# A change to a kernel

A Trainium2 kernel in raw Bass. Each change is traced through the code before it is run; then its result is given, and at the end why.

## The inputs

From the reference program:

~~~python
kernel_name = 'mk_gnn_resnorm_d2_gnn_r8_460da1'
~~~

The reference program's inputs, by name, type and shape:

~~~text
x: float32 [12500, 64]
src: int32 [400000]
dst: int32 [400000]
edge_attr_3: float32 [400000, 3]
L0_gnn_g: float32 [64, 192]
L0_gnn_mu: float32 [3, 3]
L0_gnn_sigma: float32 [3, 3]
L0_gnn_root_w: float32 [64, 64]
L0_gnn_bias: float32 [64]
L1_gnn_W_self1: float32 [64, 64]
L1_gnn_W_neigh1: float32 [64, 64]
L1_gnn_b1: float32 [64]
L1_gnn_W_self2: float32 [64, 64]
L1_gnn_W_neigh2: float32 [64, 64]
L1_gnn_b2: float32 [64]
~~~

## The kernel

This version passes the check below. Parts that the changes do not touch are left out, as marked.

~~~python
from contextlib import ExitStack
import concourse.bass as bass
from concourse import mybir
F32 = mybir.dt.float32
I32 = mybir.dt.int32
F16 = mybir.dt.float16
BF16 = mybir.dt.bfloat16
ALU = mybir.AluOpType
ACT = mybir.ActivationFunctionType
AX_X = mybir.AxisListType.X
P = 128
D = 64
K = 3
A = 3
LN_EPS = 1e-5
SIGMA_EPS = 1e-14
NT = 98
KB = 32
W = 4
JW = P // W
NU = JW // 2
RU = 4
U = 4
CB = KB // U
HB = NT // 2
HP = NT + 1
GW = NT * W
CW = HP * W
NW = NT * JW
AW = K * D + 1
TW = 3 * D
PK = 4096
DT = 2
T4 = 16
TM = 48
AT1, AT2 = 40, 104
LP = AT2 + 8
RE = 13896
ROWS = (1, 2, 1, 0)
RB = sum(ROWS)
T_WIN, T_B0, T_CHUNK, T_TILES, T_XT = 0, 11, 12, 12 + U, 12 + U + U // 2
PO = 256
T_X = T_XT + 1
TW_ = T_X + 2 * JW + 2
LW = JW // 2
BIG = float(1 << 23)
PIECES = 14
PARTS = ((0, 26), (26, 24), (50, 24), (74, 24))
def gnn_kernel(nc, x, src, dst, attr, g, mu, sigma, root_w, bias, w_self1, w_neigh1, b1,
               w_self2, w_neigh2, b2, out):
    N = x.shape[0]
    E = src.shape[0]
    NB = NT * KB
    GE = KB * P
    FULL = E // GE
    REST = E - FULL * GE
    LAST = N - (NT - 1) * P
    EVEN = FULL // 16 * 16
    PAD = NT * P - 1
    assert FULL == NT - 1 and 0 < REST < GE and REST % P == 0 and 0 < LAST < P and PAD >= N
    count = [nc.dram_tensor(f"count{k}", [3, n, P, NT, P], BF16).ap() for k, (_, n) in enumerate(PARTS)]
    idx_d = nc.dram_tensor("idx_d", [P, NB], I32).ap()
    cols_d = nc.dram_tensor("cols_d", [4, P, NB], F32).ap()
    tab_d = nc.dram_tensor("tab_d", [NT, TW_], I32).ap()
    win_d = nc.dram_tensor("win_d", [NT, JW], I32).ap()
    with ExitStack() as ctx:
        def sb(name, shape, dt=F32):
            return ctx.enter_context(nc.sbuf_tensor(name, shape, dt))
        def sem(name):
            return ctx.enter_context(nc.semaphore(name))
# ... lines 71 to 143 left out
        tab = sb("tab", [1, 2 * TW_], I32)
# ... lines 145 to 186 left out
        both, behind2, merged_i, parts_i, parts = sca, bmx, winw, wi, wf
        win_p = bmn
        pw = [ctx.enter_context(nc.psum_tensor(f"pw{i}", [P, 2, 512], F32)) for i in range(4)]
# ... lines 190 to 207 left out
        a_mrg = sem("a_mrg")
# ... lines 209 to 219 left out
        s_tick = [sem(f"s_tick{k}") for k in range(5)]
        a_idx = [sem(f"a_idx{s}") for s in range(2)]
        a_col = sem("a_col")
        a_g = [[sem(f"a_g{s}{u}") for u in range(U)] for s in range(2)]
# ... lines 224 to 269 left out
        FIELDS = 5
        nats = [src_nat, dst_nat] + [w_nat[:, k, :] for k in range(K)]
        stages = [src_st, dst_col] + [wst[:, k, :] for k in range(K)]
        QUADS = KB // 4
        def evacuate(eng, n, done):
            f, q = divmod(n, QUADS)
            eng.wait_ge(s_tr, n + 1)
            o = stages[f].rearrange("p (g k) -> p k g", k=KB)[:, 4 * q:4 * q + 4, :]
            i = pb[n % 4][:, 0:4 * NT].rearrange("p (k g) -> p k g", k=4)
            (eng.copy if eng is nc.scalar else eng.tensor_copy)(o, i).then_inc(done, 1)
        def on_act(n):
            return n < 2 * QUADS or n % 2 == 1
        def done_act(n):
            return sum(on_act(m) for m in range(n + 1))
        def done_dve(n):
            return sum(not on_act(m) for m in range(n + 1))
        FIX = {n: f for f, n in enumerate(sorted({n for _, n in PARTS}))}
        assert len(FIX) == 2
        MU_DONE, ID_DONE, H_DONE = 1, 4, 7
        NORM = ((11, 0, 28), (18, 28, 56), (25, 56, 84), (27, 84, NT))
        def loaded(eng, row, lo, hi, names):
            return nc.values_load_multi_w_load_instructions(
                row, engines=[eng], min_val=lo, max_val=hi,
                skip_runtime_bounds_check_because="the tables hold counts of the shapes")[1]
        @block.sync
        def _(sp):
            sp.wait_ge(s_pad, 1)
            for flat, nat, name in ((src, src_nat, "src"), (dst, dst_nat, "dst")):
                sp.dma_start(nat[0:EVEN, :].bitcast(I32), flat[0:EVEN * GE].rearrange("(g e) -> g e", e=GE)).then_inc(s_load[name], 16)
                for q in range(EVEN, NT):
                    n = GE if q < FULL else REST
                    sp.dma_start(nat[q:q + 1, 0:n].bitcast(I32).rearrange("o (k e) -> o k e", e=P),
                                 flat[q * GE:q * GE + n].rearrange("(o k e) -> o k e", o=1, e=P)).then_inc(s_load[name], 16)
# ... lines 303 to 306 left out
            sp.wait_ge(s_src, 16)
            def load_idx(t, s):
                sp.dma_start(idx[:, s, :], idx_d[:, bass.ds(t * KB, KB)]).then_inc(a_idx[s], 16)
            def load_cols(t, s):
                sp.wait_ge(a_col, t * 32 + 1)
                sp.sem_inc(s_tick[4], 1)
                sp.dma_start(cols[:, s], cols_d.rearrange("f p b -> p f b")[:, :, bass.ds(t * KB, KB)]).then_inc(a_col, 16)
                sp.dma_start(tab[0:1, s * TW_:(s + 1) * TW_], tab_d[bass.ds(t, 1), :]).then_inc(a_col, 16)
            for s in range(2):
                load_idx(s, s)
            for k in range(K):
                sp.dma_start(w0[(k % 2) * D:(k % 2) * D + D, k // 2, :], g[:, k * D:(k + 1) * D]).then_inc(s_wt, 16)
# ... lines 319 to 323 left out
            sp.wait_ge(s_tabw, 1)
            sp.dma_start(tab_d, tabw[0:NT, :]).then_inc(s_tabs, 16)
            sp.dma_start(win_d, winw[0:NT, :]).then_inc(s_tabs, 16)
            for k in range(K):
                sp.wait_ge(s_eva, done_act((k + 3) * QUADS - 1))
                sp.wait_ge(s_evv, done_dve((k + 3) * QUADS - 1))
                sp.dma_start(cols_d[1 + k], wst[:, k, :]).then_inc(s_outw, 16)
            sp.wait_ge(s_outw, 16 * K)
            sp.wait_ge(s_out0, 16)
            sp.wait_ge(s_tabs, 32)
            sp.sem_inc(a_col, 1)
            for s in range(2):
                load_cols(s, s)
            for u in range(U):
                sp.wait_ge(a_g[0][u], 16 * CB)
            load_idx(2, 0)
            def after(part, t, s, last=False, rows=True):
                base = PARTS[part][0]
                if rows:
                    for u in range(U):
                        sp.wait_ge(a_g[1 - s][u], (t + base + s) * (8 * CB) + 16 * CB)
                        sp.sem_inc(s_tick[4], 1)
                    load_idx(t + (base + 3), 1 - s)
                sp.wait_ge(a_evac, t * NU + (base * NU + NU + 2))
                sp.sem_inc(s_tick[4], 1)
                sp.wait_ge(a_bnd, t + (base + 1))
                sp.sem_inc(s_tick[4], 1)
                sp.dma_start(tile_of(count[part][0], t), stage[:, s, None, 0:NT, :]).then_inc(a_st[s], 16)
                if not last:
                    sp.wait_ge(a_list, t + (base + 1))
                    sp.sem_inc(s_tick[4], 1)
                    load_cols(t + (base + 2), s)
            def tile_of(c, t):
                return c.rearrange("t p h n -> p t h n")[:, bass.ds(t, 1)]
            for s in range(2):
                sp.sem_inc(a_st[s], 1)
            for part, (base, n) in enumerate(PARTS):
                end = part == len(PARTS) - 1
                with sp.Fori(0, n // 2 - 2 * end, 1) as i:
                    for s in range(2):
                        after(part, i * 2 + s, s)
                if end:
                    after(part, n - 4, 0)
                    after(part, n - 3, 1, rows=False)
                    for s in range(2):
                        after(part, n - 2 + s, s, True, False)
            sp.wait_ge(e_clr, 1)
            sp.dma_start(x_all[:, 0:NT - 1, :], x[0:(NT - 1) * P, :].rearrange("(t p) d -> p t d", p=P)).then_inc(e_x, 16)
            sp.dma_start(x_all[0:LAST, NT - 1, :], x[(NT - 1) * P:N, :]).then_inc(e_x, 16)
            sp.wait_ge(s_cfg, 5)
            planes = sp.value_load(cfg[0:1, 2:3], min_val=1, max_val=3)
# ... lines 375 to 379 left out
            for part, (base, n) in enumerate(PARTS):
                sp.reg_mov(sent[part], 1)
                with sp.Fori(0, tiles[n], 1) as c:
                    v = nc.s_assert_within(sp.snap(c - tiles[n] + n, min_val=0, max_val=n - 1), 0, n - 1,
                                           skip_runtime_bounds_check_because="the last tiles of a part")
                    sp.dma_start(ftab[0:1, :], win_d[bass.ds(v + base, 1), :]).then_inc(f_tab, 16)
                    sp.wait_ge(f_dig, sp.snap(fixed, min_val=1, max_val=NT + 1))
# ... lines 387 to 402 left out
            def load_counts(part, t, s):
                with sp.Fori(0, planes, 1) as pl:
                    for h in range(2):
                        sp.wait_ge(d_fr[s][h], sp.snap(free[s], min_val=1, max_val=6 * NT))
                        sp.dma_start(ring[:, s, None, None, h * HB:(h + 1) * HB, :],
                                     count[part].rearrange("l t p h n -> p l t h n")[:, bass.ds(pl, 1), bass.ds(t, 1), h * HB:(h + 1) * HB, :]
                                     ).then_inc(d_ld[s][h], 16)
                    sp.reg_add(free[s], free[s], 1)
# ... lines 411 to 418 left out
        def _(pool):
            pool.iota(iota[:], [[1, P]], base=0, channel_multiplier=0, allow_small_or_imprecise_dtypes=True).then_inc(s_const, 1)
            pool.wait_ge(s_const, 1)
            pool.iota(pidx[:], [[1, 1]], base=0, channel_multiplier=1, allow_small_or_imprecise_dtypes=True).then_inc(s_const, 1)
            pool.wait_ge(s_const, 2)
            pool.iota(iperm[:], [[1, NT], [NT, W]], base=0, channel_multiplier=0, allow_small_or_imprecise_dtypes=True).then_inc(s_const, 1)
            pool.wait_ge(s_const, 3)
            pool.iota(tile128[:], [[P, NT]], base=0, channel_multiplier=0, allow_small_or_imprecise_dtypes=True).then_inc(s_const, 1)
            pool.wait_ge(s_const, 4)
            pool.iota(tile_g[:], [[-GW * JW, NT]], base=0, channel_multiplier=0, allow_small_or_imprecise_dtypes=True).then_inc(s_const, 1)
            pool.wait_ge(s_const, 5)
            pool.iota(win_g[:], [[-GW, JW]], base=0, channel_multiplier=0, allow_small_or_imprecise_dtypes=True).then_inc(s_const, 1)
            pool.wait_ge(s_v, H_DONE)
            pool.wait_ge(s_src, 16)
            pool.sem_inc(a_wg, 2 * U)
            pool.sem_inc(a_wgd, 2 * U)
            with pool.Fori(0, NT // 2, 1) as i:
                for s in range(2):
                    pool.wait_ge(a_idx[s], 16 * (i + 1))
                    for u in range(U):
                        pool.wait_ge(a_wg, 2 * U * i + (U * s + u + 1))
                        pool.sem_inc(s_tick[1], 1)
                        pool.wait_ge(a_wgd, 2 * U * i + (U * s + u + 1))
                        pool.sem_inc(s_tick[1], 1)
                        for b in range(CB):
                            pool.indirect_dma_start(
                                out=gath[:, s, u * CB + b, :], out_offset=None, in_=x,
                                in_offset=bass.IndirectOffsetOnAxis(ap=idx[:, s, u * CB + b:u * CB + b + 1], axis=0),
                            ).then_inc(a_g[s][u], 16)
        @block.scalar
        def _(act):
            act.dma_start(musig[:, 0, :], mu.rearrange("k a -> (k a)").partition_broadcast(P)).then_inc(s_pre, 16)
            act.dma_start(musig[:, 1, :], sigma.rearrange("k a -> (k a)").partition_broadcast(P)).then_inc(s_pre, 16)
            act.wait_ge(s_pad, 2)
            act.dma_start(attr_nat[0:EVEN], attr[0:EVEN * GE, :].rearrange("(g e) a -> g e a", e=GE)).then_inc(s_load["attr"], 16)
            for q in range(EVEN, NT):
                n = GE if q < FULL else REST
                act.dma_start(attr_nat[q:q + 1, 0:n, :].rearrange("o (k e) a -> o k (e a)", e=P),
                              attr[q * GE:q * GE + n, :].rearrange("(o k e) a -> o k (e a)", o=1, e=P)).then_inc(s_load["attr"], 16)
            for j, b in enumerate((bias, b1, b2)):
                act.dma_start(bias_t[:, j, :], b.partition_broadcast(P)).then_inc(s_wt, 16)
            for n in range(2 * QUADS):
                evacuate(act, n, s_eva)
            act.wait_ge(s_load["attr"], 16 * (NT - EVEN + 1))
            act.wait_ge(s_v, MU_DONE)
            for j in range(K * A):
                if j:
                    act.wait_ge(s_sq, 2 * j)
                act.activation(sq_nat, attr_nat[:, :, j % A], ACT.Square,
                               bias=consts[0:NT, 0, j:j + 1]).then_inc(s_sq, 1)
            act.wait_ge(s_sq, 2 * K * A)
            for k in range(K):
                act.activation(w_nat[:, k, :], w_nat[:, k, :], ACT.Exp).then_inc(s_nat[2 + k], 1)
            for n in range(2 * QUADS, FIELDS * QUADS):
                if on_act(n):
                    evacuate(act, n, s_eva)
            act.sem_inc(a_evac, 2)
            act.sem_inc(a_chunk, 2)
            def rows(s, u, v):
                for b in range(sum(ROWS[:v]), sum(ROWS[:v + 1])):
                    bb = u * CB + b
                    for k in range(K):
                        ins = act.activation(wgath[:, u % 2, b, k * D:(k + 1) * D], gath[:, s, bb, :], ACT.Copy,
                                             scale=cols[:, s, 1 + k, bb:bb + 1])
                    if b == RB - 1:
                        ins.then_inc(a_wg, 1)
            places = [act.alloc_register(f"place{k}") for k in range(T_B0)]
            def copied(t, s):
                act.wait_ge(a_mrg, t * 8 + (2 - 8 * TM))
                act.sem_inc(s_tick[2], 1)
                act.load(places, tab[0:1, s * TW_:s * TW_ + T_B0])
                for j in range(JW):
                    v = act.snap(places[T_WIN + j // 3], min_val=0, max_val=(1 << 24) - 1)
                    at = nc.s_assert_within(act.snap(v // PO ** (j % 3) % PO, min_val=0, max_val=AT2), 0, AT2,
                                            skip_runtime_bounds_check_because="the tables hold places of two columns")
                    ins = act.copy(both[:, :, j], gr[:, bass.ds(at, 2)])
                ins.then_inc(a_mrg, 1)
            def windows(i, s, last, merged=False):
                act.wait_ge(a_st[s], 16 * i + 1)
                act.sem_inc(s_tick[2], 1)
                for u in range(U):
                    ahead = u < U - 1 or not last
                    s2, u2 = (s, u + 1) if u < U - 1 else (1 - s, 0)
                    i2 = i if (u < U - 1 or s == 0) else i + 1
                    if ahead:
                        act.wait_ge(a_chunk, 2 * U * i + (U * s + u + 2))
                        act.sem_inc(s_tick[2], 1)
                        if u2 == 0:
                            act.wait_ge(a_col, 64 * i2 + (32 * s2 + 33))
                            act.sem_inc(s_tick[2], 1)
                        act.wait_ge(a_g[s2][u2], 16 * CB * (i2 + 1))
                        act.sem_inc(a_land, 1)
                    for jj in range(4):
                        j = 4 * u + jj
                        act.wait_ge(a_used, 2 * NU * i + (s * NU + j + RU + 1))
                        act.copy(stage[:, s, :, j * 2 * W:(j + 1) * 2 * W].rearrange("p h (w n) -> p w h n", w=2),
                                 pu[j % 3][:, :, 0:CW].rearrange("p w (h n) -> p w h n", n=W)).then_inc(a_evac, 1)
                        if ahead:
                            rows(s2, u2, jj)
                        if merged and j == NU - 4:
                            copied(i * 2 + (s + 1), 1 - s)
            act.wait_ge(a_ones, 1)
            act.wait_ge(a_col, 33)
            act.wait_ge(a_g[0][0], 16 * CB)
            act.sem_inc(a_land, 1)
            for v in range(4):
                rows(0, 0, v)
            with act.Fori(0, TM // 2 - 1, 1) as i:
                for s in range(2):
                    windows(i, s, False)
            windows(TM // 2 - 1, 0, False)
            windows(TM // 2 - 1, 1, False, True)
            with act.Fori(0, (NT - TM) // 2 - 1, 1) as i:
                for s in range(2):
                    windows(i + TM // 2, s, False, True)
            windows(NT // 2 - 1, 0, False, True)
            windows(NT // 2 - 1, 1, True)
            def deviation_of(b, lo, hi):
                act.wait_ge(e_st, b + 1)
                act.activation(stat[:, 2, lo:hi], stat[:, 1, lo:hi], ACT.Sqrt, bias=eps_t[:], scale=1.0 / D).then_inc(e_sd, 1)
            def rows_of(c):
                s, n = c % 2, min(4, NT - 4 * c)
                act.copy(cat0[:, s, 0:n, K * D:2 * P], x_all[:, 4 * c:4 * c + n, :]).then_inc(e_xc, 1)
            act.wait_ge(e_x, 32)
            act.wait_ge(f_done, 1)
            rows_of(0)
            rows_of(1)
            for c in range(25):
                s, n = c % 2, min(4, NT - 4 * c)
                act.wait_ge(e_tr, c + 1)
                if c >= 2:
                    act.wait_ge(e_mm, c - 1)
                for h in range(2):
                    ins = act.copy(catT0[:, s, h, 0:n, :], pb[2 * s + h][:, 0:n * P].rearrange("p (t q) -> p t q", q=P))
# ... lines 553 to 565 left out
            for n in range(2):
# ... lines 567 to 570 left out
                def transposed(t, s):
                    act.wait_ge(m["tr"], t + 3)
                    act.wait_ge(m["mm"], t + 1)
                    act.copy(catT[:, s, :], pb[2 + s][:, 0:P]).then_inc(m["ca"], 1)
                def deviation(t, s, last=False):
                    act.wait_ge(d_var, t + 1)
                    act.activation(sd, bag[:, 1:2], ACT.Sqrt, bias=eps_t[:], scale=1.0).then_inc(m["sd"], 1)
                    act.wait_ge(m["post"], t + 3)
                    if last:
                        act.dma_start(out[(NT - 1) * P:N, :], ot[0:LAST, s, :]).then_inc(m[f"out{s}"], 16)
                    else:
                        act.dma_start(out[bass.ds(t * P, P), :], ot[:, s, :]).then_inc(m[f"out{s}"], 16)
                transposed(0, 0)
# ... lines 584 to 591 left out
                if n:
                    deviation(NT - 1, 1, True)
        @block.tensor
        def _(pe):
            pe.wait_ge(s_v, ID_DONE)
            waits = {0: s_nat[0], 1: s_nat[1], 2: s_nat[2], 3: s_nat[3], 4: s_nat[4]}
            def field(f):
                pe.wait_ge(waits[f], 1)
                for q in range(QUADS):
                    n = f * QUADS + q
                    if n >= 4:
                        pe.wait_ge(s_eva, done_act(n - 4))
                        if done_dve(n - 4):
                            pe.wait_ge(s_evv, done_dve(n - 4))
                    for j in range(4):
                        t = pe.transpose(pb[n % 4][:, j * NT:(j + 1) * NT],
                                         nats[f][:, (4 * q + j) * P:(4 * q + j + 1) * P], ident[0:NT, 0:NT])
                    t.then_inc(s_tr, 1)
# ... lines 610 to 624 left out
            pe.wait_ge(s_pre_t, 1)
            pe.matmul(pb[5][0:NT, 0:2], tri[0:NT, :], top[0:NT, :], start=True, stop=True).then_inc(s_tile, 1)
            pe.wait_ge(s_same, 1)
            pe.matmul(pb[4][0:NT, 256:257], ones_t, same_p[:, 0:1], start=True, stop=True).then_inc(s_same, 1)
            for f in range(2, FIELDS):
                field(f)
# ... lines 631 to 636 left out
            for k in range(2):
                pe.matmul(sums[k][:, 0:AW], zero[:, 0:P], zero[:, 0:AW], start=True, stop=True).then_inc(a_comb[k], 1)
            oh = [pe.alloc_register(f"oh{k}") for k in range(2)]
            xr = pe.alloc_register("xr")
# ... lines 641 to 649 left out
            def part_of(word, c, size, top):
                v = pe.snap(word, min_val=0, max_val=(1 << 24) - 1)
                return pe.snap(v // size if c else v % size, min_val=1, max_val=top)
# ... lines 653 to 666 left out
            def rest(many):
                pe.wait_ge(x_add, pe.snap(xk, min_val=1, max_val=1 << 24))
                pairs(extra, many, lambda q: q % RU + RU, None)
                pe.reg_add(xk, xk, 1)
# ... lines 671 to 689 left out
            def evacuated(t, n):
                if n == 0:
                    pe.wait_ge(a_evac, t * NU + 2)
                elif n >= 3:
                    pe.wait_ge(a_evac, t * NU + n)
# ... lines 695 to 711 left out
            def next_of(t):
                return pe.snap((t + 1) % 2, min_val=0, max_val=1)
            def first_tile(t):
# ... lines 715 to 717 left out
                for u in range(U):
                    if u % 2 == 0:
                        pe.load(many_w, tab[0:1, bass.ds(s * TW_ + (T_X + u // 2 * LW), LW)])
                    for n in range(u * NU // U, (u + 1) * NU // U):
# ... lines 722 to 726 left out
                        pe.matmul(pu[n % 3][:, 1, 0:1], zero[:, 0:P], zero[:, 0:1], start=False, stop=False,
                                  skip_group_check=True).then_inc(a_used, 1)
                        if n % (NU // U) == 1:
                            chunk(t, s, u)
                pe.sem_inc(a_list, 1)
            def listed(s):
                with pe.Fori(0, pe.snap(xn, min_val=1, max_val=JW), 1) as e:
                    v = pe.snap(xw, min_val=JW, max_val=(1 << 24) - 1)
                    rest(pe.snap(v // JW, min_val=1, max_val=NB // 2))
                    pe.load([xw], tab[0:1, bass.ds(s * TW_ + e * 2 + (T_X + 2), 1)])
                pe.sem_inc(a_list, 1)
            def tile_counts(t, pairs_w, late=True):
                s = pe.snap(t % 2, min_val=0, max_val=1) if not isinstance(t, int) else t % 2
                for u in range(U):
# ... lines 741 to 763 left out
            pe.wait_ge(s_bound, 1)
            pe.matmul(pb[5][0:1, 0:P], bound[:, 0:1], ident[:], start=True, stop=True).then_inc(s_bound, 1)
            pe.wait_ge(s_cfg, 5)
            planes = pe.value_load(cfg[0:1, 2:3], min_val=1, max_val=3)
# ... lines 768 to 785 left out
            def turned(c):
                s, n = c % 2, min(4, NT - 4 * c)
                pe.wait_ge(e_cat, c + 1)
                pe.wait_ge(e_xc, c + 1)
                if c >= 2:
                    pe.wait_ge(e_ca, c - 1)
                for h in range(2):
                    for t in range(n):
                        ins = pe.transpose(pb[2 * s + h][:, t * P:(t + 1) * P], cat0[:, s, t, h * P:(h + 1) * P], ident[:])
                ins.then_inc(e_tr, 1)
            def weighted(c):
                s, n = c % 2, min(4, NT - 4 * c)
                pe.wait_ge(e_ca, c + 1)
                if c >= 2:
                    pe.wait_ge(e_z, c - 1)
                for t in range(n):
                    for h in range(2):
                        ins = pe.matmul(pb[6 + s][:, t * D:(t + 1) * D], catT0[:, s, h, t, :], w0[:, h, :],
                                        start=(h == 0), stop=(h == 1))
                ins.then_inc(e_mm, 1)
# ... lines 806 to 814 left out
            for n in range(2):
# ... lines 816 to 835 left out
                def turn(t, s):
                    pe.wait_ge(m["cat"], t + 1)
                    pe.wait_ge(m["ca"], t + 1)
                    pe.transpose(pb[2 + s][:, 0:P], cat[:, s, :], ident[:]).then_inc(m["tr"], 1)
                def apply(t, s):
                    pe.wait_ge(m["ca"], t + 3)
                    pe.wait_ge(m["post"], t + 1)
                    pe.matmul(pb[4 + s][:, 0:D], catT[:, s, :], weights[:], start=True, stop=True).then_inc(m["mm"], 1)
                dense(0, 0)
                dense(1, 1)
# ... lines 846 to 855 left out
        def _(dve):
            chain = [0]
            def link(ins):
                chain[0] += 1
                ins.then_inc(s_v, 1)
                dve.wait_ge(s_v, chain[0])
            V = nc.vector
# ... lines 863 to 910 left out
            link(V.tensor_scalar(hand[0:NT, 2:3], hand[0:NT, 0:1], float(AT1 - AT2), float(NB + AT2 - 2 * AT1), ALU.mult, ALU.add))
            def scan(a, b, size, rows):
                step = 1
                while step < size:
                    V.tensor_tensor(b[rows, 0, step:size], a[rows, 0, step:size], a[rows, 0, 0:size - step], ALU.max)
                    V.tensor_copy(b[rows, 0, 0:step], a[rows, 0, 0:step])
                    V.tensor_tensor(b[rows, 1, 0:size - step], a[rows, 1, 0:size - step], a[rows, 1, step:size], ALU.max)
                    link(V.tensor_copy(b[rows, 1, size - step:size], a[rows, 1, size - step:size]))
                    a, b = b, a
                    step *= 2
                return a
# ... lines 922 to 951 left out
            def gauss(j):
                k, a = divmod(j, A)
                dve.wait_ge(s_sq, 2 * j + 1)
                if a == 0:
                    V.tensor_scalar(w_nat[:, k, :], sq_nat, consts[0:NT, 3, j:j + 1], None, ALU.mult).then_inc(s_sq, 1)
                else:
                    V.scalar_tensor_tensor(w_nat[:, k, :], sq_nat, consts[0:NT, 3, j:j + 1], w_nat[:, k, :],
                                           ALU.mult, ALU.add).then_inc(s_sq, 1)
# ... lines 960 to 970 left out
            def running(a, b):
                step = 1
                while step < JW:
                    V.tensor_tensor(b[:, :, step:JW], a[:, :, step:JW], a[:, :, 0:JW - step], ALU.add)
                    link(V.tensor_copy(b[:, :, 0:step], a[:, :, 0:step]))
                    a, b = b, a
                    step *= 2
                return a
# ... lines 979 to 1070 left out
            def add_sums(k, side):
                done = dve.snap(cs[side], min_val=1, max_val=1 << 24)
                a = acc[:, bass.ds(dve.snap(prev[side], min_val=0, max_val=NT - 1), 1), :].rearrange("p t a -> p (t a)")
                dve.wait_ge(a_comb[side], done)
                dve.wait_ge(a_add, k)
                V.tensor_tensor(a, sums[side][:, 0:AW], a, ALU.add).then_inc(a_add, 1)
            def ones_of(r, b, base):
                one = isinstance(r, int)
                V.tensor_tensor(lo1h[:, r] if one else lo1h[:, bass.ds(r, 1)].rearrange("p o c b -> p (o c) b"), iota_2[:],
                                locol[:, bass.ds(b, 2)][:, None, :].broadcast_to([P, P, 2]), ALU.is_equal)
                for h in range(2):
                    out_c = comp[:, r, h, 0:GW] if one else comp[:, bass.ds(r, 1), h, 0:GW].rearrange("p o c -> p (o c)")
                    if isinstance(base, float):
                        ins = V.tensor_scalar(out_c, iperm[:], base, gcol[:, bass.ds(b + h, 1)], ALU.add, ALU.is_equal)
                    else:
                        ins = V.tensor_scalar(out_c, iperm[:], gcol[:, bass.ds(b + h, 1)], base, ALU.subtract, ALU.is_equal)
                return ins
            def ones_at(r, j, at, even):
                V.tensor_tensor(lo1h[:, r], iota_2[:], lr[:, None, bass.ds(even, 2)].broadcast_to([P, P, 2]), ALU.is_equal)
                for h in range(2):
                    ins = V.tensor_scalar(comp[:, r, h, 0:GW], iperm[:], float(GW * j), gr[:, bass.ds(at + h, 1)],
                                          ALU.add, ALU.is_equal)
                return ins
            def pairs_of(b0, many, base, free, slot):
                with dve.Fori(0, many, 1) as c:
                    q = dve.snap(xr, min_val=1, max_val=1 << 24)
                    r = slot(q)
                    dve.wait_ge(x_used, q + free)
                    b = nc.s_assert_within(b0 + c * 2, 0, NB, skip_runtime_bounds_check_because="b0 + 2 many <= NB + 1")
                    ones_of(r, b, base).then_inc(x_rdy, 1)
                    dve.reg_add(xr, xr, 1)
            def rest_of(b0, many, base):
                pairs_of(b0, many, base, RU, lambda q: q % RU + RU)
            def rest_used():
                dve.wait_ge(x_used, dve.snap(xr, min_val=1, max_val=1 << 24) + (2 * RU - 1))
            words = [dve.alloc_register(f"word{k}") for k in range(T_X + 2)]
            def part_of(word, c, size, low, top):
                v = dve.snap(word, min_val=0, max_val=(1 << 24) - 1)
                return dve.snap(v // size if c else v % size, min_val=low, max_val=top)
            def slot_of(t):
                return dve.snap(t % 2, min_val=0, max_val=1) if not isinstance(t, int) else t % 2
            def words_of(t, s):
                dve.wait_ge(a_col, t * 32 + 33)
                dve.sem_inc(s_tick[3], 1)
                dve.load(words, tab[0:1, bass.ds(s * TW_, T_X + 2)])
            def prepare(t, s, u):
                dve.wait_ge(a_land, U * t + (u + 1))
                dve.sem_inc(s_tick[3], 1)
                dve.wait_ge(a_chunk, U * t + (u + 1))
                dve.sem_inc(s_tick[3], 1)
                n, side = CB - RB, u % 2
                here = cols[:, bass.ds(s, 1), :, u * CB:(u + 1) * CB].rearrange("p o f b -> p (o f) b")
                V.tensor_tensor(wgath[:, side, RB:CB, 0:K * D].rearrange("p b (k d) -> p b k d", d=D),
                                gath[:, bass.ds(s, 1), u * CB + RB:(u + 1) * CB, :].rearrange("p o b d -> p (o b) d")[:, :, None, :]
                                .broadcast_to([P, n, K, D]),
                                here[:, 1:1 + K, RB:CB].rearrange("p k b -> p b k")[:, :, :, None].broadcast_to([P, n, K, D]),
                                ALU.mult).then_inc(a_wgd, 1)
                first = part_of(words[T_CHUNK + u], 0, P, 0, NT - 1)
                many = part_of(words[T_CHUNK + u], 1, P, 1, NT)
                with dve.Fori(0, many, 1) as c:
                    k = dve.snap(ck, min_val=1, max_val=1 << 24)
                    tile = nc.s_assert_within(first + c, 0, NT - 1,
                                              skip_runtime_bounds_check_because="first + many <= NT")
                    made = [dve.snap(cs[k], min_val=1, max_val=1 << 24) for k in range(2)]
                    for k2 in range(2):
                        dve.wait_ge(a_oh[k2], made[k2])
                    V.tensor_scalar(local[:], here[:, 0, :], tile128[:, bass.ds(tile, 1)], None, ALU.subtract).then_inc(a_loc, 1)
                    add_sums(k, side)
                    dve.wait_ge(a_loc, k)
                    V.tensor_tensor(onehot[:, side], iota[:, None, :].broadcast_to([P, CB, P]),
                                    local[:, :, None].broadcast_to([P, CB, P]),
                                    ALU.is_equal).then_inc(a_oh[side], 1)
                    dve.reg_mov(prev[side], tile)
                    dve.reg_add(cs[side], cs[side], 1)
                    dve.reg_add(ck, ck, 1)
            def tile_base(t):
                return tile_g[:, t:t + 1] if isinstance(t, int) else tile_g[:, bass.ds(t, 1)]
            def at_hand(t, pairs_w):
                dve.wait_ge(a_pair, t * NU)
                n = (AT1, AT2)[pairs_w - 1]
                b0 = nc.s_assert_within(dve.snap(words[T_B0], min_val=0, max_val=NB - n), 0, NB - n,
                                        skip_runtime_bounds_check_because="the tables hold batches up to NB - n")
                for k in range(2):
                    V.tensor_copy(lr[:, k * LP:k * LP + n], locol[:, bass.ds(b0 + k, n)])
                V.tensor_scalar(gr[:, 0:n], gcol[:, bass.ds(b0, n)], tile_base(t), None, ALU.add).then_inc(a_hand, 1)
                dve.wait_ge(a_hand, t + (1 - DT))
            def merge_step(t, k):
                dve.wait_ge(a_mrg, t * 8 + (k - 8 * TM))
            def merge_ahead(t):
                dve.wait_ge(a_col, t * 32 + 33)
                dve.sem_inc(s_tick[3], 1)
                dve.load(many_w[0:1], tab[0:1, bass.ds(slot_of(t) * TW_ + T_B0, 1)])
                b0 = nc.s_assert_within(dve.snap(many_w[0], min_val=0, max_val=NB - AT1), 0, NB - AT1,
                                        skip_runtime_bounds_check_because="the tables hold batches up to NB - AT1")
                V.tensor_scalar(gr[:, 0:AT1], gcol[:, bass.ds(b0, AT1)], tile_base(t), float(P), ALU.add, ALU.mult).then_inc(a_mrg, 1)
                merge_step(t, 1)
                V.tensor_tensor(gr[:, 0:AT1], gr[:, 0:AT1], locol[:, bass.ds(b0, AT1)], ALU.add).then_inc(a_mrg, 1)
            def merge(t):
                merge_step(t, 3)
                V.tensor_tensor(both[:], both[:], win_p[:, None, :].broadcast_to([P, 2, JW]), ALU.subtract).then_inc(a_mrg, 1)
                merge_step(t, 4)
                V.tensor_scalar(behind2[:], both[:, 0, :], 0.0, BIG, ALU.is_lt, ALU.mult).then_inc(a_mrg, 1)
                merge_step(t, 5)
                V.tensor_tensor(both[:, 0, :], both[:, 0, :], behind2[:], ALU.add).then_inc(a_mrg, 1)
                merge_step(t, 6)
                V.tensor_tensor(merged_i[:], both[:, 0, :], both[:, 1, :], ALU.min).then_inc(a_mrg, 1)
                merge_step(t, 7)
                V.tensor_scalar(parts_i[:, 0, :], merged_i[:], 7, None, ALU.logical_shift_right)
                V.tensor_scalar(parts_i[:, 1, :], merged_i[:], P - 1, None, ALU.bitwise_and).then_inc(a_mrg, 1)
                merge_step(t, 8)
            def merged_counts(t, last=False):
                s = slot_of(t)
                dve.wait_ge(a_pair, t * NU)
                V.tensor_copy(parts[:], parts_i[:]).then_inc(a_hand, 1)
                words_of(t, s)
                dve.wait_ge(a_hand, t + (1 - DT))
                for u in range(U):
                    for n in range(u * NU // U, (u + 1) * NU // U):
                        dve.wait_ge(a_used, t * NU + (n + 1))
                        r = 2 * n % (2 * RU)
                        for w in range(2):
                            j = 2 * n + w
                            V.tensor_scalar(lo_flat[:, r, w, :], iota_h[:], parts[:, 1, j:j + 1], None, ALU.is_equal)
                            ins = V.tensor_scalar(comp[:, r, w, 0:GW], iperm[:], parts[:, 0, j:j + 1], None, ALU.is_equal)
                        ins.then_inc(a_pair, 1)
                        if n == 1:
                            listed(t - 1, slot_of(t + 1) if not isinstance(t, int) else 1 - t % 2)
                            base_of(t)
                        if n % (NU // U) == 1:
                            prepare(t, s, u)
                        if n == NU // 2 + 1 and not last:
                            merge_ahead(t + 1)
                        if n == NU - 2 and not last:
                            merge(t + 1)
                for k in range(2):
                    dve.reg_mov(xw[k], words[T_X + k])
                dve.reg_mov(xn, words[T_XT])
            def base_of(t):
                V.tensor_scalar(wbase[:], win_g[:], tile_base(t), None, ALU.add).then_inc(a_base, 1)
                dve.wait_ge(a_base, t + 1)
                dve.sem_inc(s_tick[3], 1)
            def bound_of(t, s):
                V.tensor_reduce(bound[:, t:t + 1] if isinstance(t, int) else bound[:, bass.ds(t, 1)],
                                stage[:, bass.ds(s, 1), NT, :].rearrange("p o n -> p (o n)"), AX_X, ALU.max).then_inc(a_bnd, 1)
            def first_tile(t):
                s = slot_of(t)
                words_of(t, s)
                base_of(t)
                for u in range(U):
                    if u % 2 == 0:
                        dve.load(many_w, tab[0:1, bass.ds(s * TW_ + (T_X + u // 2 * LW), LW)])
                    for n in range(u * NU // U, (u + 1) * NU // U):
                        for w in range(2):
                            word = many_w[(2 * n + w) % LW]
                            pairs_of(part_of(word, 0, PK, 0, NB - 2), part_of(word, 1, PK, 1, NB // 2),
                                     float(GW * (2 * n + w)) if t == 0 else wbase[:, 2 * n + w:2 * n + w + 1], 0, lambda q: q % (2 * RU))
                        if n % (NU // U) == 1:
                            prepare(t, s, u)
# ... lines 1229 to 1231 left out
            def listed(t, s):
                with dve.Fori(0, dve.snap(xn, min_val=1, max_val=JW), 1) as e:
# ... lines 1234 to 1238 left out
                    rest_of(b0, many, wbase[:, bass.ds(j, 1)])
                    dve.load(xw, tab[0:1, bass.ds(s * TW_ + e * 2 + (T_X + 2), 2)])
                    rest_used()
                    dve.wait_ge(a_evac, t * NU + (NU + 2))
# ... lines 1243 to 1246 left out
                bound_of(t, s)
            def tile_counts(t, pairs_w, late=True):
                s = slot_of(t)
                words_of(t, s)
                at_hand(t, pairs_w)
                if not late:
                    base_of(t)
                for u in range(U):
                    for n in range(u * NU // U, (u + 1) * NU // U):
                        dve.wait_ge(a_used, t * NU + (n + 1 + RU - RU // pairs_w))
                        for w in range(2):
                            j = 2 * n + w
                            v = dve.snap(words[T_WIN + j // 3], min_val=0, max_val=(1 << 24) - 1)
                            at = nc.s_assert_within(dve.snap(v // PO ** (j % 3) % PO, min_val=0, max_val=AT2), 0, AT2,
                                                    skip_runtime_bounds_check_because="the tables hold places of four columns")
                            even = nc.s_assert_within(dve.snap(at % 2 * (LP - 1) + at, min_val=0, max_val=LP + AT2), 0, LP + AT2,
                                                      skip_runtime_bounds_check_because="a place in one of two copies")
                            for p in range(pairs_w):
                                ins = ones_at((j * pairs_w + p) % (2 * RU), j, at + 2 * p, even + 2 * p)
                        ins.then_inc(a_pair, 1)
                        if late and n == 2 // pairs_w - 1:
                            listed(t - 1, slot_of(t + 1) if not isinstance(t, int) else 1 - t % 2)
                            base_of(t)
                        if n % (NU // U) == 1:
# ... lines 1271 to 1277 left out
            dve.sem_inc(a_pair, DT * NU)
            tile_counts(DT, 2, late=False)
            with dve.Fori(0, T4 - DT - 1, 1) as i:
                tile_counts(i + (DT + 1), 2)
# ... lines 1282 to 1284 left out
            with dve.Fori(0, TM - T4, 1) as i:
                tile_counts(i + T4, 1)
            dve.wait_ge(a_pair, TM * NU)
            merge_ahead(TM)
            merge(TM)
# ... lines 1290 to 1364 left out
            GR = [(c, c % 2, min(4, NT - 4 * c)) for c in range(25)]
            def scale(c, s, n):
                if c >= 2:
                    dve.wait_ge(e_tr, c - 1)
                V.tensor_tensor(cat0[:, s, 0:n, 0:K * D], acc[:, 4 * c:4 * c + n, 0:K * D],
                                rcnt[:, 4 * c:4 * c + n, None].broadcast_to([P, n, K * D]), ALU.mult).then_inc(e_cat, 1)
            def biased(c, s, n):
                dve.wait_ge(e_mm, c + 1)
                V.tensor_tensor(z0[:, s, 0:n, :], pb[6 + s][:, 0:n * D].rearrange("p (t d) -> p t d", d=D),
                                bias_t[:, 0:1, :].broadcast_to([P, n, D]), ALU.add).then_inc(e_z, 1)
            def residual(c, s, n):
                dve.wait_ge(e_y, c + 1)
                V.tensor_tensor(acc[:, 4 * c:4 * c + n, 0:D], y0[:, s, 0:n, :], x_all[:, 4 * c:4 * c + n, :], ALU.add).then_inc(e_res, 1)
# ... lines 1378 to 1381 left out
                def wide(k):
                    return stat[:, k, lo:hi, None].broadcast_to([P, hi - lo, D])
# ... lines 1384 to 1407 left out
            PARTS_N = 7
# ... lines 1409 to 1428 left out
                def average(t, s):
                    dve.reg_add(seen[s], seen[s], planes)
                    dve.wait_ge(d_fr[s][1], dve.snap(seen[s], min_val=1, max_val=1 << 24))
                    dve.wait_ge(m["tr"], t + 1)
                    V.tensor_reduce(tot[:, s, :], pb[s][:, 0:TW].rearrange("p (c d) -> p d c", c=3), AX_X, ALU.add).then_inc(m["sum"], 1)
                    dve.wait_ge(m["sum"], t + 3)
                    V.tensor_scalar(cat[:, s, D:2 * D], tot[:, s, :], rcnt[:, bass.ds(t, 1)] if not isinstance(t, int) else rcnt[:, t:t + 1],
                                    None, ALU.mult)
                    V.tensor_reduce(cat[:, s, 0:D], tile_of(table, t), AX_X, ALU.add).then_inc(m["cat"], 1)
                def tile_of(tb, t):
                    one = tb[:, t:t + 1] if isinstance(t, int) else tb[:, bass.ds(t, 1)]
                    return one.rearrange("p o c d -> p (o d) c")
                def piece_of(tb, t, c):
                    one = tb[:, t:t + 1, c, :] if isinstance(t, int) else tb[:, bass.ds(t, 1), c, :]
                    return one.rearrange("p o d -> p (o d)")
                def hidden(t, s, i):
                    dve.wait_ge(m["mm"], t + 3)
                    V.tensor_tensor(zt, pb[4 + s][:, 0:D], bias_t[:, 1, :], ALU.add).then_inc(d_st, 1)
                    dve.wait_ge(d_st, t * 4 + 1)
                    V.tensor_scalar(piece_of(T2, t, 0), zt, 0.0, None, ALU.max).then_inc(d_st, 1)
                    dve.wait_ge(d_st, t * 4 + 2)
                    dve.wait_ge(m["post"], t + 2)
                    V.scalar_tensor_tensor(rt, zt, 0.0, piece_of(T2, t, 0), ALU.max, ALU.subtract).then_inc(d_st, 1)
                    dve.wait_ge(d_st, t * 4 + 3)
                    V.tensor_copy(piece_of(T2, t, 1), rt).then_inc(d_st, 1)
                    dve.wait_ge(d_st, t * 4 + 4)
                    V.tensor_tensor(piece_of(T2, t, 2), rt, piece_of(T2, t, 1), ALU.subtract).then_inc(m["post"], 1)
# ... lines 1456 to 1485 left out
_INS = ["x", "src", "dst", "edge_attr_3", "L0_gnn_g", "L0_gnn_mu", "L0_gnn_sigma", "L0_gnn_root_w", "L0_gnn_bias",
        "L1_gnn_W_self1", "L1_gnn_W_neigh1", "L1_gnn_b1", "L1_gnn_W_self2", "L1_gnn_W_neigh2", "L1_gnn_b2"]
def kernel(**inputs):
# ... lines 1489 to 1493 left out
    for name in _INS:
        a = np.ascontiguousarray(inputs[name])
        arrays[f"in_{name}"] = a
        args.append(nc.dram_tensor(f"in_{name}", a.shape, mybir.dt.from_np(a.dtype), kind="ExternalInput").ap())
    shape = arrays["in_x"].shape
    args.append(nc.dram_tensor("out", shape, F32, kind="ExternalOutput").ap())
# ... lines 1500 to 1503 left out
~~~

## The check

Each version is built for the chip and then run in the instruction-level simulator with its race detector on. The run must end, and the outputs must be finite and agree with the reference within bounds. A version can fail by a data race, a semaphore race, a deadlock, NaN or inf, wrong values, a read of memory that it has not written, or a refusal by the build. The simulator fills memory that was never written with NaN and refuses most reads of bytes that still belong to an earlier tile.

## Change 1, to the kernel above

~~~diff
--- before.py
+++ after.py
@@ -339,11 +339,6 @@
             load_idx(2, 0)
             def after(part, t, s, last=False, rows=True):
                 base = PARTS[part][0]
-                if rows:
-                    for u in range(U):
-                        sp.wait_ge(a_g[1 - s][u], (t + base + s) * (8 * CB) + 16 * CB)
-                        sp.sem_inc(s_tick[4], 1)
-                    load_idx(t + (base + 3), 1 - s)
                 sp.wait_ge(a_evac, t * NU + (base * NU + NU + 2))
                 sp.sem_inc(s_tick[4], 1)
                 sp.wait_ge(a_bnd, t + (base + 1))
@@ -353,6 +348,11 @@
                     sp.wait_ge(a_list, t + (base + 1))
                     sp.sem_inc(s_tick[4], 1)
                     load_cols(t + (base + 2), s)
+                if rows:
+                    for u in range(U):
+                        sp.wait_ge(a_g[1 - s][u], (t + base + s) * (8 * CB) + 16 * CB)
+                        sp.sem_inc(s_tick[4], 1)
+                    load_idx(t + (base + 3), 1 - s)
             def tile_of(c, t):
                 return c.rearrange("t p h n -> p t h n")[:, bass.ds(t, 1)]
             for s in range(2):
@@ -445,6 +445,9 @@
                                 out=gath[:, s, u * CB + b, :], out_offset=None, in_=x,
                                 in_offset=bass.IndirectOffsetOnAxis(ap=idx[:, s, u * CB + b:u * CB + b + 1], axis=0),
                             ).then_inc(a_g[s][u], 16)
+                        if u % 2:
+                            pool.wait_ge(a_g[s][u], 16 * CB * (i + 1))
+                            pool.sem_inc(s_tick[1], 1)
         @block.scalar
         def _(act):
             act.dma_start(musig[:, 0, :], mu.rearrange("k a -> (k a)").partition_broadcast(P)).then_inc(s_pre, 16)
@@ -483,17 +486,19 @@
                     if b == RB - 1:
                         ins.then_inc(a_wg, 1)
             places = [act.alloc_register(f"place{k}") for k in range(T_B0)]
-            def copied(t, s):
-                act.wait_ge(a_mrg, t * 8 + (2 - 8 * TM))
-                act.sem_inc(s_tick[2], 1)
-                act.load(places, tab[0:1, s * TW_:s * TW_ + T_B0])
-                for j in range(JW):
+            def copied(t, s, part=None):
+                if not part:
+                    act.wait_ge(a_mrg, t * 8 + (2 - 8 * TM))
+                    act.sem_inc(s_tick[2], 1)
+                    act.load(places, tab[0:1, s * TW_:s * TW_ + T_B0])
+                for j in range(JW) if part is None else range(8 * part, 8 * part + 8):
                     v = act.snap(places[T_WIN + j // 3], min_val=0, max_val=(1 << 24) - 1)
                     at = nc.s_assert_within(act.snap(v // PO ** (j % 3) % PO, min_val=0, max_val=AT2), 0, AT2,
                                             skip_runtime_bounds_check_because="the tables hold places of two columns")
                     ins = act.copy(both[:, :, j], gr[:, bass.ds(at, 2)])
-                ins.then_inc(a_mrg, 1)
-            def windows(i, s, last, merged=False):
+                if part is None or part == 3:
+                    ins.then_inc(a_mrg, 1)
+            def windows(i, s, last, merged=None):
                 act.wait_ge(a_st[s], 16 * i + 1)
                 act.sem_inc(s_tick[2], 1)
                 for u in range(U):
@@ -515,8 +520,10 @@
                                  pu[j % 3][:, :, 0:CW].rearrange("p w (h n) -> p w h n", n=W)).then_inc(a_evac, 1)
                         if ahead:
                             rows(s2, u2, jj)
-                        if merged and j == NU - 4:
+                        if merged == "first" and j == NU - 4:
                             copied(i * 2 + (s + 1), 1 - s)
+                        if merged == "parts" and 6 <= j < 10:
+                            copied(i * 2 + (s + 1), 1 - s, j - 6)
             act.wait_ge(a_ones, 1)
             act.wait_ge(a_col, 33)
             act.wait_ge(a_g[0][0], 16 * CB)
@@ -527,11 +534,11 @@
                 for s in range(2):
                     windows(i, s, False)
             windows(TM // 2 - 1, 0, False)
-            windows(TM // 2 - 1, 1, False, True)
+            windows(TM // 2 - 1, 1, False, "first")
             with act.Fori(0, (NT - TM) // 2 - 1, 1) as i:
                 for s in range(2):
-                    windows(i + TM // 2, s, False, True)
-            windows(NT // 2 - 1, 0, False, True)
+                    windows(i + TM // 2, s, False, "parts")
+            windows(NT // 2 - 1, 0, False, "parts")
             windows(NT // 2 - 1, 1, True)
             def deviation_of(b, lo, hi):
                 act.wait_ge(e_st, b + 1)
@@ -1198,7 +1205,7 @@
                             base_of(t)
                         if n % (NU // U) == 1:
                             prepare(t, s, u)
-                        if n == NU // 2 + 1 and not last:
+                        if n == 4 and not last:
                             merge_ahead(t + 1)
                         if n == NU - 2 and not last:
                             merge(t + 1)
~~~

### Trace

1. The hunks, in order.
   - SP `after`: the block of `a_g[1 - s][u]` waits plus `load_idx(t + (base + 3), 1 - s)` moves from the front to the end. It touches `idx`, `a_g`, `a_idx`, `s_tick[4]`.
   - Pool: after each odd `u`, a wait on `a_g[s][u]` and a tick on `s_tick[1]`.
   - ACT `copied`: may run in four parts of 8 columns. It touches `places`, `tab`, `gr`, `both`, `a_mrg`.
   - ACT `windows`: `merged` is now None, "first" (j == 12) or "parts" (j = 6..9).
   - ACT calls: tile 47 uses "first"; tiles 48 to 96 use "parts".
   - DVE `merged_counts`: `merge_ahead(t + 1)` moves from n == 9 to n == 4 (NU = 16).

2. Does the later `load_idx` break protection of `idx`? With CB = 8 a tile adds 128 to each `a_g`. For t = 0, s = 0 the wait is `a_g[1] >= 128`, the gather of tile 1, before tile 3 overwrites slot 1. For t = 1, s = 1 it is (1+1)*64+128 = 256 on `a_g[0]`, the gather of tile 2, before tile 4. For t = 93, s = 1 it is 94*64+128 = 6144 on `a_g[0]`, 48 gathers, so tile 94, before tile 96. The waits still stand directly before the overwrite, and the bases 26, 50, 74 are even, so slots agree. The WAR is closed.

3. Did anything rely on the old place of those waits, ahead of `load_cols(t + 2)`? That load overwrites `cols` and `tab` slot s, tile t's data.
   - ACT reads `cols` for tile t in `rows`, whose last chunk falls in window u = 2 of tile t; `a_evac >= t*16+18` means all sixteen evacuations of tile t are done, and the engine is strict FIFO by the Trainium skill's TensorE page.
   - DVE reads `cols` in `prepare(t, s, 3)` at n = 13, and the tail of `tab` in `listed(t)`; `bound_of` follows both and raises `a_bnd`.
   - PE reads `tab` in `listed`, followed by `a_list`.
   - ACT reads `tab` for `places` of tile t during tile t-1.

   All four remain waited for before `load_cols`. The removed position protected tile t+1's gather, which uses the other slot and `idx`.

4. Can the later `load_idx` starve the gather? Tile T's indices come at the end of `after(T-3)`, which needs `a_list` for T-3 (signalled while PE is in T-2) and the gather of T-2. That gather needs indices from `after(T-5)` and consumption of T-4. The first consumer of gather T is window u = 3 of tile T-1. Every edge points to an earlier tile, so no cycle. At the end, `after(n - 4, 0)` loads 97, the last one; later calls have `rows=False`.

5. Pool's new waits: in tile T = 2i+s, after chunk 1, Pool waits `a_g[s][1] >= 128*(i+1)`. The eight DMAs it just issued supply exactly the last 128. Their inputs are already given, so they finish without later Pool work. Can a later increment meet this wait? The next increments of that semaphore are Pool's own, issued afterwards. SP's wait on the same value is met before `load_idx(T+2)`, without which Pool cannot gather T+2. ACT's wait precedes its `a_wg`, which Pool awaits. No semaphore race.

6. Does DVE at n == 4 hang on `a_col >= (t+1)*32+33`? For t = 48 it needs 1601, i.e. 1 + 32*50, loads 0 to 49. `load_cols(49)` is in `after(47)`: it needs all evacuations of tile 47, `a_bnd >= 48` and `a_list >= 48`. `a_bnd` comes from `listed(47)`, called at n == 1 of tile 48, already issued. PE's placement of its `listed` in `tile_counts` is left out; yet DVE at n == 1 runs `rest_used()`, which waits for PE to have consumed those pairs, so PE serves them with only pairs up to n = 1, and its `a_list` follows. SP reaches `after(47)` after `after(46)`, whose final waits are gather 47, consuming tile 45. Nothing asks for DVE's n = 5 of tile 48. In the old order SP would have waited gather 48 too; that wait is now behind the load. No cycle.

7. Is `gr` overwritten too soon by the earlier `merge_ahead(t+1)`? Its previous readers are ACT copies for tile t, in window t-1. DVE's `merge(t)` at n = 14 of t-1 waits for step 3, raised on ACT's last copy, and then step 8, before tile t begins. `merged_counts` itself reads `parts`, `locol` only in `listed`/`merge_ahead`, `gr` only in `merge_ahead`, and never `lr`. For t = 48, `merge(TM)` likewise finishes first, after `a_pair >= TM*NU` closes the `ones_at` reads. Closed.

8. Is `both` written too early? At j = 6 of window t, `copied(t+1, part 0)` waits `a_mrg >= (t+1-48)*8+2`. The first increment of that group comes after DVE waited step 8 of tile t, so the reads of `both` by `merge(t)` are complete. Waits per group: 1 and 2 from DVE, 3 from ACT's part 3, 4 to 8 from DVE. Part 3 alone increments, so the count of 8 stays exact. An increment on the last copy covers parts 0 to 2 since ACT is FIFO; `rows` already spreads over windows with one increment in the same manner.

9. Does part slicing cover 32 columns with the right places? Ranges 0-7, 8-15, 16-23, 24-31; `not part` is true for 0, so the wait and `act.load(places, ...)` run there. `rows` and the evacuation never write `places`, so registers 2 to 10 survive until j = 9. `j // 3` reaches 10, inside T_B0 = 11. The slot `1 - s` matches tile 2i+s+1. Its `tab` row has landed, since DVE waited `a_col` before raising `a_mrg`.

10. Could ACT at j = 6 and DVE lock? ACT reaches j = 6 after `a_used` for pair 6, thus after DVE's n = 6, beyond `merge_ahead` at 4. Window u = 2 (j = 8) waits for `a_chunk >= 4t+4`, with the initial 2 two chunks of tile t; they need `prepare` at n = 1 and 5. PE's `chunk` is called at n = 1, 5 in the printed `first_tile`; the later tile loop is left out. DVE's step 3 wait at n = 14 needs ACT at j = 9, with pairs to 14 already given. Ordered.

11. DVE's registers: `merge_ahead` loads `many_w[0:1]` only; `prepare` at 5, 9, 13 and the closing `reg_mov` use `words`. Tile coverage: loop 24 trips gives 48 to 95, then 96; DVE skips the merge in its last tile. Increments and copies match one for one.

12. No fault follows from the printed lines. The riskiest access is the early rewrite of `gr` and `both` for tile t+1; `merge_step(t, 8)` at the end of `merge(t)` closes it, and `listed` at n == 1 supplies the signals `a_col` depends on. The forecast is a pass, with residual risk in the unseen PE `tile_counts`.

Verdict before the run: it passes the check (chance of passing: 87 in 100).

### Result

The version passed the check. It also gave the right result on a Trainium2 chip.

## Why change 1 passed

A near version failed with a semaphore race:

~~~text
SemaphoreRace: Pool (I-1485) waits for semaphore $140 a_g00 >= 16, which can be met by Pool (I-1476) (incremented it to 16) and also by Pool (I-1479) (incremented it to 32): on hardware the wait may pass after either.
~~~

From that version to this one (the hunks that bear on the fault; 6 others are left out):

~~~diff
--- before.py
+++ after.py
@@ -442,17 +442,11 @@
                         pool.sem_inc(s_tick[1], 1)
                         for b in range(CB):
-                            if b >= 2:
-                                pool.wait_ge(a_g[s][u], 16 * CB * i + 16 * (b - 1))
-                                pool.sem_inc(s_tick[1], 1)
-                            elif u:
-                                pool.wait_ge(a_g[s][u - 1], 16 * CB * i + 16 * (CB - 1 + b))
-                                pool.sem_inc(s_tick[1], 1)
-                            elif s:
-                                pool.wait_ge(a_g[0][U - 1], 16 * CB * i + 16 * (CB - 1 + b))
-                                pool.sem_inc(s_tick[1], 1)
                             pool.indirect_dma_start(
                                 out=gath[:, s, u * CB + b, :], out_offset=None, in_=x,
                                 in_offset=bass.IndirectOffsetOnAxis(ap=idx[:, s, u * CB + b:u * CB + b + 1], axis=0),
                             ).then_inc(a_g[s][u], 16)
+                        if u % 2:
+                            pool.wait_ge(a_g[s][u], 16 * CB * (i + 1))
+                            pool.sem_inc(s_tick[1], 1)
         @block.scalar
         def _(act):
~~~

The easiest place to break was the new throttle on Pool. Eight gathers per `u` share one semaphore `a_g[s][u]`, and `pool.wait_ge(a_g[s][u], 16 * CB * (i + 1))` asks for the whole total: each trip adds 8 × 16 = 128, and the trip's eight gathers are all issued before the wait. No subset reaches the value. The next increments of that semaphore come in trip i + 1, issued later on Pool, so only one set of completions can meet the wait.

The near version waited inside the `b` loop with `16 * CB * i + 16 * (b - 1)`. At i = 0, b = 2 that is 16 while two gathers are in flight. The message names this: I-1485 waits for `a_g00 >= 16`, which I-1476 or I-1479 may meet. The deciding rule is in the message, and the Trainium skill's DMA page agrees: with two DMAs in flight on one semaphore, only the full count says that data landed.

The merge move holds as well. `merge_step(t, 3)` follows ACT's single increment after part 3, and `merge_step(t, 8)` ends one group before the next rewrites `gr` and lets ACT rewrite `both`. The moved `load_idx` still follows its four `a_g` waits.

The trace in hindsight. The forecast was right. Step 5 decided it: the eight DMAs just issued "supply exactly the last 128", 8 × 16, and the next increments are issued afterwards. Steps 7 and 8 closed `gr` and `both`. Recounted: 6144 = 94 × 64 + 128, and 1601 = 1 + 32 × 50, and the 24 trips cover tiles 48 to 95. Step 6 inferred PE's `a_list` from `rest_used()`, and step 10 took the place of `chunk` from `first_tile`; both rested on left-out PE lines. The pass settles in the simulator the doubt whether `merge_ahead` at n == 4 can hang. Step 12 ranked the merge buffers as riskiest, while the near version failed at Pool's waits.

To carry over. When a wait is added to throttle DMAs that share a semaphore, check that its value is the sum of every increment issued on it so far, save those ordered after the increments it counts; a partial value with two DMAs in flight and unordered can be met by either.
